# A change to a kernel

A Trainium2 kernel in raw Bass. Each change is traced through the code before it is run; then its result is given, and at the end why.

## The kernel

This version passes the check below. Parts that the changes do not touch are left out, as marked.

~~~python
from contextlib import ExitStack
import numpy as np
import concourse.bass as bass
from concourse import mybir
F32 = mybir.dt.float32
BF16 = mybir.dt.bfloat16
I32 = mybir.dt.int32
ALU = mybir.AluOpType
ACT = mybir.ActivationFunctionType
AX = mybir.AxisListType
P = 128
T = 2048
NT = T // P
TB = 4
BL = TB * P
NB = T // BL
H = 16
D = P // H
EPS = 1e-5
FF = 512
FC = FF // P
# ... lines 22 to 24 left out
PACK = [
# ... lines 26 to 35 left out
    ("f_w1", FF), ("f_b1", FC), ("f_w2", FC * P),
# ... lines 37 to 47 left out
class Chain:
    def __init__(self, eng, sem, base=0):
        self.eng, self.sem, self.base, self.n = eng, sem, base, 0
# ... lines 51 to 53 left out
    def wait(self):
        self.eng.wait_ge(self.sem, self.base + self.n)
def alone(eng, M):
    eng.sem_inc(M.s_alone, 1)
class Scratch:
    def __init__(self, nc, ctx, layer):
        self.nc, self.ctx, self.layer, self.sems = nc, ctx, layer, []
        ctx.callback(self.clear)
    def clear(self):
        if self.sems:
            self.nc.clear_and_free_semaphores(self.sems)
            self.nc.all_engine_barrier()
    def sb(self, name, shape, dt=F32):
        return self.ctx.enter_context(self.nc.sbuf_tensor(f"{self.layer}_{name}", shape, dt))
    def ps(self, name, shape, dt=F32):
        return self.ctx.enter_context(self.nc.psum_tensor(f"{self.layer}_{name}", shape, dt))
    def sem(self, name):
        self.sems.append(self.nc.alloc_semaphore(f"{self.layer}_{name}"))
        return self.sems[-1]
def norm_stats(dve, M, own, src, st, mv, eps=EPS):
    for j in range(TB):
        own(dve.bn_stats(st[:, j, :], src(j)))
    own.wait()
    dve.memset(M.spare[:, 0:1], 0.0)
    for j in range(TB):
        own(dve.bn_aggr(mv[:, j, :], st[:, j, :]))
    own.wait()
    return own(dve.tensor_scalar(mv[:, :, 1], mv[:, :, 1], eps, None, ALU.add))
def norm_apply(dve, own, src, mv, rstd, dst):
# ... lines 83 to 89 stand in the diff
        self.out = S.sb(name + "_out", [P, TB, P])
        self.var = S.sem(name + "_var_ready")
# ... lines 92 to 98 stand in the diff
        dve.wait_ge(self.inv, i + 1)
        norm_apply(dve, own, src, self.mv, self.rstd, self.out)
        own.wait()
    def dve(self, dve, M, own, src, i):
        self.stats(dve, M, own, src)
        self.apply(dve, own, src, i)
    def pool(self, pool, M, i):
        pool.wait_ge(self.var, i + 1)
        pool.tensor_tensor(self.rstd[:, :], self.mv[:, :, 1], M.mhalf[:, 0:TB], ALU.pow).then_inc(self.inv, 1)
def turn(pe, M, dst, src):
    for j in range(TB):
        last = pe.transpose(dst[:, j * P:(j + 1) * P], src[:, j, :], M.eye)
    return last
class Front:
    def __init__(self, S, pad=0, hT=None):
        self.norm = Norm(S, "front")
        self.pad = pad
        self.hT = hT if hT is not None else S.sb("hT", [P, pad + BL])
        self.bank = S.ps("front_bank", [P, BL])
        self.turned = S.sem("front_turned")
        self.ready = S.sem("front_ready")
    def stats(self, dve, M, own, i):
        self.norm.stats(dve, M, own, lambda j: M.X[:, i * TB + j, :])
    def apply(self, dve, M, own, i, after=None):
        if after is not None:
            dve.wait_ge(self.turned, after)
        self.norm.apply(dve, own, lambda j: M.X[:, i * TB + j, :], i)
        dve.sem_inc(self.norm.done, 1)
    def dve(self, dve, M, own, i):
        self.stats(dve, M, own, i)
        self.apply(dve, M, own, i)
    def pool(self, pool, M, i):
        self.norm.pool(pool, M, i)
    def pe(self, pe, M, i):
        pe.wait_ge(self.norm.done, i + 1)
        turn(pe, M, self.bank, self.norm.out).then_inc(self.turned, 1)
    def act(self, act, i, dst=None):
        act.wait_ge(self.turned, i + 1)
# ... lines 137 to 144 stand in the diff
        self.norm.stats(dve, M, own, y)
    def apply(self, dve, M, own, y, i):
        self.norm.apply(dve, own, y, i)
        own(dve.tensor_tensor(M.X[:, bass.ts(i, TB), :], M.X[:, bass.ts(i, TB), :], self.norm.out[:, :, :], ALU.add))
        own.wait()
        dve.sem_inc(self.norm.done, 1)
    def dve(self, dve, M, own, y, i):
        self.stats(dve, M, own, y, i)
        self.apply(dve, M, own, y, i)
    def pool(self, pool, M, i):
        self.norm.pool(pool, M, i)
def blocks(eng, body, last=NB):
# ... lines 157 to 167 stand in the diff
    ctx = M.ctx
    M.W = ctx.enter_context(nc.sbuf_tensor("weights", [P, NW], F32))
    M.X = ctx.enter_context(nc.sbuf_tensor("x", [P, NT, P], F32))
    M.rows = ctx.enter_context(nc.sbuf_tensor("rows", [1, len(ROWS) * P], F32))
    M.ones = ctx.enter_context(nc.sbuf_tensor("ones", [1, P], F32))
    M.eyeb = ctx.enter_context(nc.sbuf_tensor("eyeb", [P, P], BF16))
    M.mhalf = ctx.enter_context(nc.sbuf_tensor("mhalf", [P, NT], F32))
    M.causal = ctx.enter_context(nc.sbuf_tensor("causal", [P, P], BF16))
    M.spare = ctx.enter_context(nc.sbuf_tensor("spare", [P, 1], F32))
    M.s_first = ctx.enter_context(nc.semaphore("first_loads"))
    M.s_rest = ctx.enter_context(nc.semaphore("other_loads"))
    M.s_alone = ctx.enter_context(nc.semaphore("waits_passed"))
    s_const = ctx.enter_context(nc.semaphore("constants"))
    M.w = lambda name, a=0, n=None: M.W[:, AT[name][0] + a:AT[name][0] + (AT[name][1] if n is None else a + n)]
    M.row = lambda name: M.rows[0:1, ROWS.index(name) * P:(ROWS.index(name) + 1) * P]
    M.eye = M.w("eye")
    cuts = [0, AT["m_ln1w"][0], AT["c_in"][0], AT["t_q"][0], NW]
    N_FIRST = 16 * 3
    M.N_REST = 16 * (2 + len(cuts) - 2)
# ... lines 187 to 212 left out
def head_mix(nc, M):
    with ExitStack() as ctx:
        S = Scratch(nc, ctx, "l0")
        front, tail = Front(S), Tail(S)
        qkvP = [S.ps(f"qkvP{k}", [P, 3 * P]) for k in range(2)]
        oP = S.ps("oP", [P, BL])
        yP = S.ps("yP", [P, TB, P])
# ... lines 220 to 238 left out
        PER = 59
        with nc.Block() as block:
# ... lines 241 to 244 left out
            def _(pe):
                def products(i, tiles):
                    for j in tiles:
                        if not (isinstance(i, int) and i * TB + j < 2):
                            pe.wait_ge(s_qkv, i * TB + j - 1)
                        pe.matmul(qkvP[j % 2][:, :], front.hT[:, j * P:(j + 1) * P], M.w("l0_qkv"),
# ... lines 251 to 255 left out
                def body(i, more):
# ... lines 257 to 262 left out
                    for j in range(TB):
                        pe.matmul(yP[:, j, :], oT[:, j * P:(j + 1) * P], M.w("l0_proj"), start=True, stop=False)
                        last = pe.matmul(yP[:, j, :], M.ones[0:1, :], M.row("l0_bproj"), start=False, stop=True)
                    last.then_inc(tail.y, 1)
# ... lines 267 to 269 left out
            def _(act):
                def evacuate(i, j):
# ... lines 272 to 274 left out
                    act.copy(qkv[:, j % 2, :], qkvP[j % 2][:, :]).then_inc(s_qkv, 1)
# ... lines 276 to 282 left out
                def body(i, more):
# ... lines 284 to 292 left out
                    act.copy(oT[:, :], oP[:, :]).then_inc(s_oT, 1)
# ... lines 294 to 296 left out
            def _(pool):
                def body(i, first, more):
                    for j in range(TB):
                        if j == 1 and not first:
                            tail.pool(pool, M, i - 1)
# ... lines 302 to 317 left out
                tail.pool(pool, M, NB - 1)
            @block.vector
            def _(dve):
                def scores(own, i, j):
# ... lines 322 to 333 left out
                    own(dve.tensor_tensor(s3, s3, mx[:, :].rearrange("p (h a) -> p h a", a=1).broadcast_to([P, H, H]), ALU.subtract))
# ... lines 335 to 348 left out
                y = lambda j: yP[:, j, :]
                def body(i, first, more, base):
                    own = Chain(dve, own_dve, base)
                    scores(own, i, 0)
                    if not first:
                        tail.stats(dve, M, own, y, i - 1)
                    scores(own, i, 1)
                    if not first:
                        tail.apply(dve, M, own, y, i - 1)
# ... lines 358 to 375 left out
                with dve.Fori(1, NB - 1) as i:
                    assert body(i, False, True, n + (i - 1) * PER) == PER
                n += (NB - 2) * PER
                n += body(NB - 1, False, False, n)
                tail.dve(dve, M, Chain(dve, own_dve, n), y, NB - 1)
GH = 4
# ... lines 382 to 389 left out
        S = Scratch(nc, ctx, "l1")
        M.U = S.sb("u", [P, NT, P])
# ... lines 392 to 404 left out
def rotary_qkv(nc, M):
    with ExitStack() as ctx:
        S = Scratch(nc, ctx, "l1a")
        outer, inner = Norm(S, "outer"), Norm(S, "inner")
        turnP = S.ps("turnP", [P, BL])
        qkvP = [S.ps(f"qkvP{k}", [P, 3 * P]) for k in range(2)]
        hT = S.sb("hT", [P, 2 + BL])
# ... lines 412 to 430 left out
        PER = 63
        with nc.Block() as block:
# ... lines 433 to 451 left out
            def _(act):
                def begin(i):
                    act.wait_ge(s_hist, i + 1)
                    act.wait_ge(s_turned, i + 1)
                    act.activation(hT[:, 2:2 + BL], turnP[:, :], ACT.Identity, scale=M.w("m_ln1w"), bias=M.w("m_ln1b")).then_inc(s_hT, 1)
                def body(i, first, more):
                    def slots(j):
# ... lines 459 to 461 left out
                        act.copy(k4[:, :, 0:3, :], p4)
                        act.copy(k4[:, :, 3:5, :], p4[:, :, 0:2, :])
                        act.copy(k4[:, :, 5:6, :], p4[:, :, 0:1, :]).then_inc(s_putk, 1)
                    for j in range(TB):
# ... lines 466 to 468 left out
                        act.copy(M.V[:, i * TB + j, :, :], qkvP[j % 2][:, 2 * P:3 * P].rearrange("p (h d) -> p h d", h=H))
                        act.copy(qk[:, j % 2, :], qkvP[j % 2][:, 0:2 * P]).then_inc(s_qk, 1)
# ... lines 471 to 518 left out
            def _(dve):
                x_tile = lambda i: lambda j: M.X[:, i * TB + j, :]
                outer_tile = lambda j: outer.out[:, j, :]
                def between(own, i):
                    outer.apply(dve, own, x_tile(i), i)
                    own(dve.tensor_copy(M.U[:, bass.ts(i, TB), :] if not isinstance(i, int) else M.U[:, i * TB:i * TB + TB, :], outer.out[:, :, :]))
                    inner.stats(dve, M, own, outer_tile)
                def finish(own, i, after=None):
                    if after is not None:
# ... lines 528 to 530 left out
                def tile(own, i, j, first):
# ... lines 532 to 541 left out
                    own(dve.tensor_tensor(r4[:, :, 0, :], t14[:, :, 0, :], t24[:, :, 0, :], ALU.subtract))
# ... lines 543 to 551 left out
                    own(dve.tensor_tensor(rot[:, 1, :], rot[:, 0, :], pj[:, 0, :], ALU.subtract))
# ... lines 553 to 555 left out
                    own(dve.tensor_tensor(pj[:, 2, :], rot[:, 1, :], pj[:, 1, :], ALU.subtract))
# ... lines 557 to 596 left out
def attention(nc, M):
# ... lines 598 to 645 left out
    with ExitStack() as ctx:
        S = Scratch(nc, ctx, "l1b")
        bank = [S.ps(f"ring{k}", [P, BL]) for k in range(RING)]
# ... lines 649 to 673 left out
        s_y = S.sem("o_normalised")
# ... lines 675 to 678 left out
        def tensor_step(pe, s, g, base):
            items = merged(firsts if s is not None else [], seconds if g is not None else [])
            banks, count = ring(items), {}
            k, n, u, e, f = 0, 0, 0, 0, 0
            def take(it):
                b, before = banks[it]
                if before is not None:
                    pe.wait_ge(s_max if before[0] == U_ else s_tfree, count[before])
# ... lines 687 to 690 left out
            for it in items:
                if it[0] == T_:
                    t = it[1]
                    tP = take(it)
                    for w in range(4):
                        src = (M.Ks if w < 2 else M.Qs)[:, t, bass.ds(s * GH + 2 * (w % 2), 2), :]
# ... lines 697 to 700 left out
                elif it[0] == Q_:
# ... lines 702 to 704 left out
                    for w in range(4):
                        src = M.Qs[:, 2 * it[1] + w % 2, bass.ds(g * GH + 2 * (w // 2), 2), :]
# ... lines 707 to 710 left out
                elif it[0] == U_:
                    _, t, h, c = it
                    if h == 0 and c == 0:
                        pe.wait_ge(s_tfree, count[(T_, t)])
# ... lines 715 to 724 left out
                elif it[0] == E_:
# ... lines 726 to 730 left out
                    if kt == 0 and p == 0:
                        pe.wait_ge(s_tfree, count[(Q_, 2 * qc + 1)])
# ... lines 733 to 763 left out
        def scalar_step(act, s, g, base):
# ... lines 765 to 767 left out
            for it in items:
# ... lines 769 to 797 left out
                elif it[0] == R_:
                    act.wait_ge(s_pv, g * NEX + e)
                    act.copy(OT[:, :], oP[:, :]).then_inc(s_oT, 1)
                elif it[0] == N_:
                    act.wait_ge(s_y, g * NB + n + 1)
                    act.wait_ge(s_tfull, base + k + 1)
                    tP = bank[banks[it][0]]
                    act.copy(OK[:, :, :, :], tP[:, :].rearrange("p (t h r) -> p t h r", t=TB, h=GH)).then_inc(s_tfree, 1)
                    k += 1
                    n += 1
        OWN = 6
        base_of = lambda s: TURNS_A + (s - 1) * (TURNS_A + TURNS_B)
        def vector_step(dve, s, g, base, ownbase):
# ... lines 811 to 815 left out
            def normalise(qc, turns, _):
# ... lines 817 to 819 left out
                dve.tensor_tensor(M.Y[:, TB * qc:TB * qc + TB, bass.ds(g * GH, GH), :], OK[:, :, :, 0:D],
                                  rec[:, :, :, :].broadcast_to([P, TB, GH, D]), ALU.mult).then_inc(s_y, 1)
# ... lines 822 to 837 left out
            if s is not None:
# ... lines 839 to 847 left out
                own(dve.tensor_tensor(nm[:, 1, :, :], nm[:, 0, :, :], slot(0), ALU.subtract))
# ... lines 849 to 851 left out
                own(dve.tensor_tensor(nm[:, 2, :, :], nm[:, 1, :, :], slot(1), ALU.subtract))
# ... lines 853 to 859 left out
        def pool_step(pool, s, g):
            if s is not None:
                if g is not None:
# ... lines 863 to 865 left out
        with nc.Block() as block:
# ... lines 867 to 881 left out
            def _(dve):
                dve.memset(mx[:, :, :, :], -3.0e38).then_inc(own_dve, 1)
                dve.sem_inc(s_y, 1)
                dve.wait_ge(own_dve, 1)
                n = 1 + vector_step(dve, 0, None, 0, 1)
                PER = OWN + NB
                with dve.Fori(1, NG) as s:
                    assert vector_step(dve, s, s - 1, base_of(s), n + (s - 1) * PER) == PER
                vector_step(dve, None, NG - 1, base_of(NG), n + (NG - 1) * PER)
# ... lines 891 to 901 left out
def project(nc, M):
    with ExitStack() as ctx:
        S = Scratch(nc, ctx, "l1c")
        tP = [S.ps(f"tP{k}", [P, BL]) for k in range(2)]
        yP = [S.ps(f"yP{k}", [P, TB, P]) for k in range(2)]
        hT = S.sb("headsT", [P, BL])
# ... lines 908 to 911 left out
        s_y = S.sem("product_in_psum")
        s_u = S.sem("u_updated")
        s_e = S.sem("expert_weights_loaded")
        with nc.Block() as block:
# ... lines 916 to 926 left out
            def _(pe):
                with pe.Fori(0, NB) as i:
# ... lines 929 to 931 left out
                    for j in range(TB):
                        last = pe.matmul(yP[0][:, j, :], hT[:, j * P:(j + 1) * P], M.w("m_proj"), start=True, stop=True)
                    last.then_inc(s_y, 1)
                    pe.wait_ge(s_u, i + 1)
            @block.scalar
            def _(act):
                with act.Fori(0, NB) as i:
                    act.wait_ge(s_t, i + 1)
                    act.copy(hT[:, :], tP[0][:, :]).then_inc(s_hT, 1)
            @block.vector
            def _(dve):
                with dve.Fori(0, NB) as i:
                    dve.wait_ge(s_y, i + 1)
                    u = M.U[:, bass.ts(i, TB), :]
                    dve.tensor_tensor(u, u, yP[0][:, :, :], ALU.add).then_inc(s_u, 1)
def experts(nc, M):
    with ExitStack() as ctx:
        S = Scratch(nc, ctx, "l1d")
        inner, tail = Norm(S, "inner"), Tail(S)
        turnP = S.ps("turnP", [P, BL])
        gP = [S.ps(f"gP{k}", [P, BL]) for k in range(2)]
        vP = [S.ps(f"vP{k}", [P, BL]) for k in range(2)]
        yP = [S.ps(f"yP{k}", [P, TB, P]) for k in range(2)]
        hT = S.sb("hT", [P, BL])
# ... lines 956 to 968 left out
        s_a = S.sem("act_ready")
        s_y = S.sem("expert_in_psum")
        s_acc = S.sem("expert_added")
        own_dve = S.sem("own_dve")
        N_FRONT = 13
        N_TAIL = 14
        PER = 26 + N_FRONT + N_TAIL
        wv = lambda n: M.E[:, n:n + P]
        u_tile = lambda i: lambda j: M.U[:, i * TB + j, :]
        with nc.Block() as block:
            @block.tensor
            def _(pe):
# ... lines 981 to 983 left out
                def logits(i):
                    pe.wait_ge(s_hT, i + 1)
                    for j in range(TB):
                        last = pe.matmul(turnP[:, j * NE:(j + 1) * NE], hT[:, j * P:(j + 1) * P], M.w("m_router"), start=True, stop=True)
                    last.then_inc(s_lg, 1)
                def body(i, more):
                    def down(e):
                        pe.wait_ge(s_a, (i * NE + e) * FC + FC)
                        if e >= 2:
                            pe.wait_ge(s_acc, i * NE + e - 1)
                        for j in range(TB):
                            for c in range(FC):
                                last = pe.matmul(yP[e % 2][:, j, :], a[:, e % 2, c, j * P:(j + 1) * P],
                                                 M.E[:, WV + (e * FC + c) * P:WV + (e * FC + c + 1) * P], start=(c == 0), stop=(c == FC - 1))
                        last.then_inc(s_y, 1)
                    for e in range(NE):
                        for c in range(FC):
                            n = e * FC + c
                            if n >= 2:
                                pe.wait_ge(s_a, i * NE * FC + n - 1)
                            pe.matmul(gP[n % 2][:, :], wv(e * 2 * FF + c * P), hT[:, :], start=True, stop=True)
                            pe.matmul(vP[n % 2][:, :], wv(e * 2 * FF + FF + c * P), hT[:, :], start=True, stop=True).then_inc(s_gP, 1)
# ... lines 1006 to 1012 left out
                    if more:
                        logits(i + 1)
                        pe.wait_ge(s_a, i * NE * FC + NE * FC)
# ... lines 1016 to 1020 left out
            def _(act):
                def begin(i):
                    act.wait_ge(s_turned, i + 1)
                    act.activation(hT[:, :], turnP[:, :], ACT.Identity, scale=M.w("m_ln2w"), bias=M.w("m_ln2b")).then_inc(s_hT, 1)
                def body(i, more):
                    for n in range(NE * FC):
                        act.wait_ge(s_gP, i * NE * FC + n + 1)
                        if n >= 2:
                            act.wait_ge(s_a, i * NE * FC + n - 1)
                        act.activation(sg[:, n % 2, :], gP[n % 2][:, :], ACT.Silu).then_inc(s_sg, 1)
                    if more:
                        begin(i + 1)
                        act.wait_ge(s_a, i * NE * FC + NE * FC)
# ... lines 1034 to 1036 left out
            def _(pool):
                inner.pool(pool, M, 0)
                inner.pool(pool, M, 1)
                with pool.Fori(1, NB - 1) as i:
                    tail.pool(pool, M, i - 1)
                    inner.pool(pool, M, i + 1)
                tail.pool(pool, M, NB - 2)
                tail.pool(pool, M, NB - 1)
            @block.vector
            def _(dve):
                def add(own, i, e):
                    dve.wait_ge(s_y, i * NE + e + 1)
                    for j in range(TB):
                        u = M.U[:, i * TB + j, :]
                        own(dve.scalar_tensor_tensor(u, yP[e % 2][:, j, :], pick[:, j, e:e + 1], u, ALU.mult, ALU.add))
                    own.wait()
                    dve.sem_inc(s_acc, 1)
                def routes(own, i):
# ... lines 1055 to 1065 left out
                    for e in range(1, NE):
                        own(dve.tensor_tensor(pick[:, :, e], hit[:, :, e], left[:, (e - 1) % 2, :], ALU.mult))
                        own.wait()
                        if e + 1 < NE:
                            own(dve.tensor_tensor(left[:, e % 2, :], left[:, (e - 1) % 2, :], pick[:, :, e], ALU.subtract))
                            own.wait()
                def body(i, first, more, base):
                    own = Chain(dve, own_dve, base)
                    for e in range(NE):
                        for c in range(FC):
                            n = e * FC + c
                            if e == 1 and c == 2 and not first:
                                tail.stats(dve, M, own, u_tile(i - 1), i - 1)
                            if e == 2 and c == 0 and not first:
                                tail.apply(dve, M, own, u_tile(i - 1), i - 1)
# ... lines 1081 to 1087 left out
                            if e >= 2 and c == 0:
                                dve.wait_ge(s_y, i * NE + e - 1)
                            dve.tensor_tensor(a[:, e % 2, c, :], sg[:, n % 2, :], vP[n % 2][:, :], ALU.mult).then_inc(s_a, 1)
# ... lines 1091 to 1095 left out
                    dve.sem_inc(tail.y, 1)
# ... lines 1097 to 1102 left out
                with dve.Fori(1, NB - 1) as i:
                    assert body(i, False, True, n + (i - 1) * PER) == PER
                n += (NB - 2) * PER
                n += body(NB - 1, False, False, n)
                tail.dve(dve, M, Chain(dve, own_dve, n), u_tile(NB - 1), NB - 1)
def long_conv(nc, M):
    G = 8
    PADW = CK - 4
    with ExitStack() as ctx:
        S = Scratch(nc, ctx, "l2")
        front, tail = Front(S, pad=3), Tail(S)
        zP = [S.ps(f"zP{k}", [P, BL]) for k in range(2)]
        cP = [S.ps(f"cP{k}", [P, BL]) for k in range(2)]
        yP = S.ps("yP", [P, TB, P])
# ... lines 1117 to 1134 left out
        FRONT = 13
        PER = 29
        with nc.Block() as block:
            @block.tensor
            def _(pe):
                pe.wait_ge(s_set, 5)
                front.pe(pe, M, 0)
                def body(i, more):
                    pe.wait_ge(front.ready, i + 1)
                    for n in range(G):
                        if n >= 2:
                            pe.wait_ge(s_z, i * G + n - 1)
                        for a in range(4):
                            last = pe.matmul(zP[n % 2][32 * a:32 * a + 32, :], M.w("c_in", 32 * n, 32),
                                             front.hT[:, 3 - a:3 - a + BL], start=True, stop=True)
# ... lines 1150 to 1161 left out
                    for j in range(TB):
                        for half in range(2):
                            pe.matmul(yP[:, j, :], ga[:, half, j * P:(j + 1) * P], M.w("c_out", half * P, P),
                                      start=(half == 0), stop=False)
                        last = pe.matmul(yP[:, j, :], M.ones[0:1, :], M.row("c_bout"), start=False, stop=True)
                    last.then_inc(tail.y, 1)
                blocks(pe, body)
            @block.scalar
            def _(act):
# ... lines 1171 to 1174 left out
                def body(i, more):
                    for n in range(G):
                        act.wait_ge(s_zP, i * G + n + 1)
                        act.activation(z[:, n, PADW:PADW + BL], zP[n % 2][:, :], ACT.Identity,
                                       bias=M.w("c_inb", n, 1)).then_inc(s_z, 1)
                    for half in range(2):
                        act.wait_ge(s_cP, i * 2 + half + 1)
                        act.activation(th[:, half, :], cP[half][:, :], ACT.Tanh, scale=0.5, bias=hb[:, half:half + 1]).then_inc(s_th, 1)
# ... lines 1183 to 1188 left out
            def _(pool):
                pool.memset(z[:, :, 0:PADW], 0.0).then_inc(s_set, 1)
                pool.memset(front.hT[:, 0:3], 0.0).then_inc(s_set, 1)
# ... lines 1192 to 1198 left out
                def body(i, more):
# ... lines 1200 to 1203 left out
                    pool.tensor_copy(front.hT[:, 0:3], front.hT[:, BL:BL + 3]).then_inc(s_hist, 1)
# ... lines 1205 to 1214 left out
                    tail.pool(pool, M, i)
                blocks(pool, body)
            @block.vector
            def _(dve):
# ... lines 1219 to 1221 left out
                own = Chain(dve, own_dve)
                front.dve(dve, M, own, 0)
                assert own.n == FRONT
                def body(i, more):
                    own = Chain(dve, own_dve, FRONT + i * PER)
                    if more:
                        front.stats(dve, M, own, i + 1)
                        front.apply(dve, M, own, i + 1, after=i + 1)
                    for half in range(2):
                        dve.wait_ge(s_th, i * 2 + half + 1)
                        own(dve.tensor_scalar(sg[:, half, :], th[:, half, :], 0.5, 0.5, ALU.mult, ALU.add))
                    own.wait()
                    for half, b in ((0, "c_ba"), (1, "c_bb")):
                        dve.scalar_tensor_tensor(ga[:, half, :], cP[half][:, :], M.w(b), sg[:, 1 - half, :],
                                                 ALU.add, ALU.mult).then_inc(s_ga, 1)
                    tail.dve(dve, M, own, lambda j: yP[:, j, :], i)
                    assert own.n == PER - (0 if more else FRONT), own.n
                blocks(dve, body)
STEPS = 5
# ... lines 1241 to 1255 stand in the diff
        s_y = S.sem("product_in_psum")
# ... lines 1257 to 1272 stand in the diff
                        for c in range(FC):
                            last = pe.matmul(yP[:, j, :], a[:, c, j * P:(j + 1) * P], M.w(w_out, c * P, P),
                                             start=(c == 0), stop=(spiking and c == FC - 1))
                        if not spiking:
                            last = pe.matmul(yP[:, j, :], M.ones[0:1, :], M.row("f_b2"), start=False, stop=True)
                    last.then_inc(s_y if spiking else tail.y, 1)
                    if more:
                        front.pe(pe, M, i + 1)
                front.pe(pe, M, 0)
                blocks(pe, body)
            @block.scalar
            def _(act):
                def body(i, more):
# ... lines 1286 to 1303 stand in the diff
                    own = Chain(dve, own_dve, FRONT + i * PER)
# ... lines 1305 to 1336 stand in the diff
                            front.apply(dve, M, own, i + 1, after=i + 1)
                        tail.dve(dve, M, own, lambda j: yP[:, j, :], i)
                    dve.sem_inc(s_yfree, 1)
                    assert own.n == PER - (0 if more else FRONT), own.n
                dve.sem_inc(s_yfree, 1)
                own = Chain(dve, own_dve)
                front.dve(dve, M, own, 0)
                assert own.n == FRONT
                blocks(dve, body)
def spiking_layer(nc, M):
    feed_forward(nc, M, "l3", "s_fc", "s_proj", True)
def last_layer(nc, M):
    feed_forward(nc, M, "l7", "f_w1", "f_w2", False)
def surprise_memory(nc, M):
    with ExitStack() as ctx:
        S = Scratch(nc, ctx, "l4")
        front, tail = Front(S), Tail(S)
        bank = [S.ps(f"bank{k}", [P, BL]) for k in range(3)]
        yP = S.ps("yP", [P, TB, P])
        q, k_, g, dec = (S.sb(n, [P, BL]) for n in ("q", "k", "surprise", "decay"))
        half = S.sb("tanh_half", [P, BL])
        m1 = S.sb("m1", [32, BL])
        hb = S.sb("half_bias", [P, 1])
        u = S.sb("u", [P, 2, BL])
        st = S.sb("state", [P, 2, BL])
# ... lines 1362 to 1369 left out
        r = S.sb("relu", [P, 2, BL])
# ... lines 1371 to 1385 left out
        s_y = S.sem("y_in_sbuf")
# ... lines 1387 to 1391 left out
        s_hP = S.sem("hidden_in_psum")
        s_r = S.sem("relu_ready")
        s_a = S.sem("act_ready")
# ... lines 1395 to 1397 left out
        FRONT = 13
        FIRST, PER = 2 + FRONT, 64
        with nc.Block() as block:
            @block.tensor
            def _(pe):
                def body(i, more):
                    pe.wait_ge(front.ready, i + 1)
                    hT = front.hT[:, :]
                    pe.matmul(bank[0][0:32, :], M.w("g_m1"), hT, start=True, stop=True).then_inc(s_m1P, 1)
                    pe.matmul(bank[1][:, :], M.w("g_k"), hT, start=True, stop=True).then_inc(s_kP, 1)
                    pe.matmul(bank[2][:, :], M.w("g_q"), hT, start=True, stop=True).then_inc(s_qP, 1)
                    pe.wait_ge(s_m1, i + 1)
                    pe.matmul(bank[0][:, :], M.w("g_m2")[0:32, :], m1[:, :], start=True, stop=True).then_inc(s_gP, 1)
                    pe.wait_ge(s_k, i + 1)
                    pe.wait_ge(s_q, i + 1)
                    for j in range(D):
                        if j >= 2:
                            pe.wait_ge(s_u, i * D + j - 1)
                        pe.matmul(bank[1 + j % 2][:, :], M.w("g_v", j * P, P), hT, start=True, stop=True).then_inc(s_vP, 1)
                    pe.wait_ge(s_prod, i * D + D)
                    for t in range(TB):
                        for j in range(D):
                            last = pe.matmul(yP[:, t, :], prod[:, j, t * P:(t + 1) * P], M.w("g_proj", j * P, P),
# ... lines 1421 to 1427 left out
                    for c in range(FC):
                        if c >= 2:
                            pe.wait_ge(s_a, i * FC + c - 1)
                        pe.matmul(bank[1 + c % 2][:, :], M.w("g_fc", c * P, P), ynT[:, :], start=True, stop=True).then_inc(s_hP, 1)
                    pe.wait_ge(s_a, i * FC + FC)
                    for t in range(TB):
                        for c in range(FC):
                            last = pe.matmul(yP[:, t, :], a[:, c, t * P:(t + 1) * P], M.w("g_cp", c * P, P),
# ... lines 1436 to 1440 left out
            def _(act):
                act.activation(hb[:, :], M.w("g_bm2"), ACT.Copy, scale=0.5).then_inc(own_act, 1)
                act.wait_ge(own_act, 1)
                def body(i, more):
                    act.wait_ge(s_m1P, i + 1)
                    act.activation(m1[:, :], bank[0][0:32, :], ACT.Relu, bias=M.w("g_bm1")[0:32, :]).then_inc(s_m1, 1)
                    act.wait_ge(s_qP, i + 1)
                    act.copy(q[:, :], bank[2][:, :]).then_inc(s_q, 1)
                    act.wait_ge(s_gP, i + 1)
                    act.activation(half[:, :], bank[0][:, :], ACT.Tanh, scale=0.5, bias=hb[:, :]).then_inc(s_g, 1)
                    act.wait_ge(s_yP, i + 1)
                    act.copy(y[:, :, :], yP[:, :, :]).then_inc(s_y, 1)
# ... lines 1453 to 1455 left out
                    act.copy(ynT[:, :], bank[0][:, :]).then_inc(s_ynT, 1)
                    for c in range(FC):
                        act.wait_ge(s_hP, i * FC + c + 1)
                        if c >= 2:
                            act.wait_ge(s_a, i * FC + c - 1)
                        act.activation(r[:, c % 2, :], bank[1 + c % 2][:, :], ACT.Relu).then_inc(s_r, 1)
# ... lines 1462 to 1464 left out
            def _(pool):
                front.pool(pool, M, 0)
                def body(i, more):
                    for j in range(D):
                        pool.wait_ge(s_st, i * D + j + 1)
                        pool.tensor_tensor(prod[:, j, :], q[:, :], st[:, j % 2, :], ALU.mult).then_inc(s_prod, 1)
# ... lines 1471 to 1474 left out
                    tail.pool(pool, M, i)
                blocks(pool, body)
            @block.vector
            def _(dve):
# ... lines 1479 to 1484 left out
                def body(i, more):
                    own = Chain(dve, own_dve, i * PER + FIRST)
# ... lines 1487 to 1495 left out
                    for j in range(D):
# ... lines 1497 to 1502 left out
                        own(dve.tensor_tensor_scan(st[:, j % 2, :], dec[:, :], u[:, j % 2, :], last_state[:, j:j + 1], ALU.mult, ALU.add))
                        own.wait()
                        dve.sem_inc(s_st, 1)
                        own(dve.tensor_copy(last_state[:, j:j + 1], st[:, j % 2, BL - 1:BL]))
# ... lines 1507 to 1509 left out
                    dve.wait_ge(s_y, i + 1)
# ... lines 1511 to 1514 left out
                    own(dve.tensor_scalar(ms[:, 1, :], ms[:, 0, :], 1.0 / P, float(np.finfo(np.float32).eps), ALU.mult, ALU.add))
# ... lines 1516 to 1522 left out
                    for c in range(FC):
                        dve.wait_ge(s_r, i * FC + c + 1)
                        dve.tensor_tensor(a[:, c, :], r[:, c % 2, :], bank[1 + c % 2][:, :], ALU.mult).then_inc(s_a, 1)
                    dve.wait_ge(s_mlp, i + 1)
                    own(dve.tensor_tensor(out[:, :, :], y[:, :, :], yP[:, :, :], ALU.add))
                    own.wait()
                    dve.sem_inc(tail.y, 1)
                    tail.dve(dve, M, own, lambda j: out[:, j, :], i)
                    assert own.n == PER - (0 if more else FRONT), own.n
                blocks(dve, body)
def channel_mix(nc, M):
    with ExitStack() as ctx:
        S = Scratch(nc, ctx, "l5")
        front, tail = Front(S, pad=1), Tail(S)
        kP = S.ps("kP", [P, BL])
        rP = S.ps("rP", [P, TB, P])
        vP = S.ps("vP", [P, TB, P])
# ... lines 1540 to 1543 left out
        relu = S.sb("relu", [P, BL])
# ... lines 1545 to 1553 left out
        s_r = S.sem("tanh_ready")
# ... lines 1555 to 1557 left out
        FRONT = 13
        FIRST, PER = 3 + FRONT, 33
        with nc.Block() as block:
# ... lines 1561 to 1577 left out
            def _(act):
                def body(i, more):
                    act.wait_ge(s_kP, i + 1)
                    act.activation(relu[:, :], kP[:, :], ACT.Relu).then_inc(s_relu, 1)
                    act.wait_ge(s_rP, i + 1)
                    act.activation(half[:, :, :], rP[:, :, :], ACT.Tanh, scale=0.5).then_inc(s_r, 1)
# ... lines 1584 to 1589 left out
            def _(pool):
                norms(pool, M, front, tail)
            @block.vector
            def _(dve):
# ... lines 1594 to 1597 left out
                first(dve.memset(front.hT[:, 0:1], 0.0))
# ... lines 1599 to 1602 left out
                def body(i, more):
                    own = Chain(dve, own_dve, i * PER + FIRST)
                    dve.wait_ge(front.ready, i + 1)
                    for k, dst in ((0, xr), (1, xk)):
                        own(dve.tensor_scalar(now[:, k, :], front.hT[:, 1:1 + BL], mu[k], None, ALU.mult))
                        own.wait()
                        own(dve.scalar_tensor_tensor(dst[:, :], front.hT[:, 0:BL], rest[:, k:k + 1], now[:, k, :], ALU.mult, ALU.add))
                    own.wait()
                    dve.sem_inc(s_mix, 1)
                    dve.tensor_copy(front.hT[:, 0:1], front.hT[:, BL:BL + 1]).then_inc(s_keep, 1)
# ... lines 1613 to 1616 left out
                    dve.tensor_tensor(ka[:, :], relu[:, :], kP[:, :], ALU.mult).then_inc(s_ka, 1)
                    dve.wait_ge(s_r, i + 1)
# ... lines 1619 to 1623 left out
                    dve.sem_inc(tail.y, 1)
                    tail.dve(dve, M, own, lambda j: y[:, j, :], i)
                    assert own.n == PER - (0 if more else FRONT), own.n
# ... lines 1627 to 1633 left out
def test_time_mlp(nc, M):
    with ExitStack() as ctx:
        S = Scratch(nc, ctx, "l6")
        M.hT = S.sb("hT_all", [P, T])
        M.kT = S.sb("kT_all", [P, T])
        M.vT = S.sb("vT_all", [P, T])
        M.M1 = S.sb("M1_all", [P, T])
        M.Kt = S.sb("K_all", [P, T])
        M.W1, M.W2h, M.W2T = (S.sb(n, [P, P]) for n in ("W1", "W2_half", "W2T"))
        M.before4, M.before2 = S.sb("before4", [P, P]), S.sb("before2", [P, P])
        M.b1, M.b2 = S.sb("b1", [P, 1]), S.sb("b2", [P, 1])
# ... lines 1645 to 1647 left out
def keys_and_values(nc, M):
    with ExitStack() as ctx:
        S = Scratch(nc, ctx, "l6a")
        front = Front(S)
        kvP = [S.ps(f"kvP{k}", [P, BL]) for k in range(2)]
        gramP = S.ps("gramP", [P, TB, P])
        keyP = S.ps("keyP", [P, BL])
# ... lines 1655 to 1662 left out
        PER = 13
        with nc.Block() as block:
            @block.tensor
            def _(pe):
                front.pe(pe, M, 0)
                def body(i, more):
                    pe.wait_ge(front.ready, i + 1)
                    for n in range(2):
                        last = pe.matmul(kvP[n][:, :], M.w("t_kv", n * P, P), front.hT[:, :], start=True, stop=True)
# ... lines 1672 to 1687 left out
            def _(act):
                block_of = lambda x, i: x[:, i * BL:(i + 1) * BL] if isinstance(i, int) else x[:, bass.ds(i * BL, BL)]
                def begin(i):
                    act.wait_ge(front.turned, i + 1)
                    act.copy(block_of(M.hT, i), front.bank[:, :])
                    front.act(act, i)
                def body(i, more):
                    act.wait_ge(s_kvP, i + 1)
                    act.copy(k4[:, :], kvP[0][:, :]).then_inc(s_k, 1)
                    act.copy(block_of(M.kT, i), kvP[0][:, :])
                    if more:
                        begin(i + 1)
                    act.copy(block_of(M.vT, i), kvP[1][:, :])
                    act.wait_ge(s_keyP, i + 1)
                    act.copy(block_of(M.Kt, i), keyP[:, :]).then_inc(s_key, 1)
# ... lines 1703 to 1709 left out
            def _(dve):
# ... lines 1711 to 1716 left out
                def body(i, more):
                    own = Chain(dve, own_dve, i * PER + n)
                    if more:
                        front.stats(dve, M, own, i + 1)
                        front.apply(dve, M, own, i + 1, after=i + 1)
                        assert own.n == PER, own.n
# ... lines 1723 to 1728 left out
def learn(nc, M):
    with ExitStack() as ctx:
        S = Scratch(nc, ctx, "l6b")
        hTP, hP, oP, gP, aaP, eeP, etP, dP = (S.ps(n, [P, BL]) for n in ("hTP", "hP", "oP", "gP", "aaP", "eeP", "etP", "dP"))
# ... lines 1733 to 1744 left out
        sem = lambda n: S.sem(n)
# ... lines 1746 to 1748 left out
        s_hP = sem("h_in_psum")
# ... lines 1750 to 1796 left out
        class Step:
            def __init__(self, c, it, NI, n0, k0, q0, p, buf=0, first=False, last=False):
                self.n = n0 + c * NI + it
                self.k = k0 + c * (NI - 1) + it
                self.q = q0 + c * (NI - 1) + it - 1
                self.p, self.first, self.last = p, first, last
                self.ae = ae[buf]
# ... lines 1804 to 1810 left out
        def tensor_pass(pe, NI, n0, k0, q0, c0):
            def body(s, c=None):
                if s.first:
                    pe.transpose(b_(hP), hb[:, :], M.eye).then_inc(s_hP, 1)
                else:
                    pe.wait_ge(s_G, s.n)
                    pe.matmul(b_(hTP), G4[:, :], M1[:, :], start=False, stop=True).then_inc(s_hT, 1)
                    pe.matmul(b_(hP), M1[:, :], G4[:, :], start=False, stop=True).then_inc(s_hP, 1)
# ... lines 1819 to 1855 left out
        def scalar_pass(act, NI, n0, k0, q0, c0):
            def body(s, c=None):
# ... lines 1858 to 1863 left out
                act.wait_ge(s_hP, s.n + 1)
                act.activation(tt[:, :], b_(hP), ACT.Tanh, scale=0.5).then_inc(s_tt, 1)
                if s.first:
                    act.wait_ge(s_d1, c0 + c + 1)
                    act.copy(M1[:, :], M.M1[:, bass.ts(c, P)])
                    act.copy(Kt[:, :], M.Kt[:, bass.ts(c, P)]).then_inc(s_m1, 1)
                act.wait_ge(s_et, s.n + 1)
                act.copy(E[:, :], b_(etP)).then_inc(s_E, 1)
# ... lines 1872 to 1874 left out
        def vector_pass(dve, NI, n0, k0, q0, c0):
            def body(s, c=None):
                aT, eT = s.ae[:, 0, :], s.ae[:, 1, :]
                if s.first:
                    dve.wait_ge(s_h0, c0 + c + 1)
                    dve.tensor_scalar(hb[:, :], b_(hTP), M.b1[:, :], None, ALU.add).then_inc(s_hb, 1)
                    dve.tensor_scalar(bv[:, :], M.vT[:, bass.ts(c, P)], M.b2[:, :], -GS, ALU.subtract, ALU.mult).then_inc(s_bv, 1)
# ... lines 1882 to 1885 left out
                dve.scalar_tensor_tensor(A2[:, s.p, :], tt[:, :], 1.0, b_(hP), ALU.add, ALU.mult).then_inc(s_A, 1)
                dve.wait_ge(s_A, s.n + 1)
                dve.scalar_tensor_tensor(w[:, :], tt[:, :], 1.0, A2[:, s.p, :], ALU.subtract, ALU.mult).then_inc(s_w, 1)
# ... lines 1889 to 1893 left out
                dve.scalar_tensor_tensor(z[:, :], tt[:, :], 2.0, w[:, :], ALU.mult, ALU.subtract).then_inc(s_z, 1)
# ... lines 1895 to 1914 left out
        def pool_pass(pool, NI, n0, k0, q0, c0):
            pool.wait_ge(s_set, 1 if n0 == 0 else 2)
            with pool.Fori(0, NCH) as c:
                own = (c0 + c) * POOL_CH
                pool.wait_ge(s_e, n0 + c * NI + NI)
                pool.tensor_tensor(diff0[:, :, :], ae[1][:, :, :], ae[0][:, :, :], ALU.subtract).then_inc(own_pool, 1)
                pool.tensor_tensor(diff[:, :, :], ae[2][:, :, :], ae[1][:, :, :], ALU.subtract).then_inc(own_pool, 1)
# ... lines 1922 to 2006 left out
def answer(nc, M):
    with ExitStack() as ctx:
        S = Scratch(nc, ctx, "l6c")
        tail = Tail(S)
        qP, hP, oP = (S.ps(n, [P, BL]) for n in ("qP", "hP", "oP"))
        yP = S.ps("yP", [P, TB, P])
# ... lines 2013 to 2015 left out
        s_hP = S.sem("hidden_in_psum")
# ... lines 2017 to 2021 left out
        PER = 14
        with nc.Block() as block:
            @block.tensor
            def _(pe):
                def query(i):
                    hT = M.hT[:, i * BL:(i + 1) * BL] if isinstance(i, int) else M.hT[:, bass.ds(i * BL, BL)]
                    pe.matmul(qP[:, :], M.w("t_q"), hT, start=True, stop=True).then_inc(s_qP, 1)
                def body(i, more):
                    pe.wait_ge(s_q, i + 1)
                    pe.matmul(hP[:, :], M.W1[:, :], q[:, :], start=True, stop=True).then_inc(s_hP, 1)
# ... lines 2032 to 2039 left out
                    last.then_inc(tail.y, 1)
# ... lines 2041 to 2043 left out
            def _(act):
                def query(i):
                    act.wait_ge(s_qP, i + 1)
                    act.copy(q[:, :], qP[:, :]).then_inc(s_q, 1)
                def body(i, more):
                    act.wait_ge(s_hP, i + 1)
                    act.activation(hs[:, :], hP[:, :], ACT.Silu, bias=M.b1[:, :]).then_inc(s_h, 1)
# ... lines 2051 to 2053 left out
                    act.activation(yT[:, :], oP[:, :], ACT.Identity, scale=2.0, bias=M.b2[:, :]).then_inc(s_yT, 1)
# ... lines 2055 to 2070 left out
        M = Mem()
        M.ctx = ctx
        M.experts_w = experts_w
# ... lines 2074 to 2144 left out
~~~

## The check

Each version is built for the chip and then run in the instruction-level simulator with its race detector on. The run must end, and the outputs must be finite and agree with the reference within bounds. A version can fail by a data race, a semaphore race, a deadlock, NaN or inf, wrong values, a read of memory that it has not written, or a refusal by the build. The simulator fills memory that was never written with NaN and refuses most reads of bytes that still belong to an earlier tile.

## Change 1, to the kernel above

~~~diff
--- before.py
+++ after.py
@@ -83,7 +83,8 @@
     for j in range(TB):
         own(dve.tensor_scalar(dst[:, j, :], src(j), mv[:, j, 0:1], rstd[:, j:j + 1], ALU.subtract, ALU.mult))
 class Norm:
-    def __init__(self, S, name):
+    def __init__(self, S, name, eps=EPS):
+        self.eps = eps
         self.st = S.sb(name + "_st", [P, TB, 6])
         self.mv = S.sb(name + "_mv", [P, TB, 2])
         self.rstd = S.sb(name + "_rstd", [P, TB])
@@ -92,7 +93,7 @@
         self.inv = S.sem(name + "_rstd_ready")
         self.done = S.sem(name + "_normalised")
     def stats(self, dve, M, own, src):
-        norm_stats(dve, M, own, src, self.st, self.mv)
+        norm_stats(dve, M, own, src, self.st, self.mv, self.eps)
         own.wait()
         dve.sem_inc(self.var, 1)
     def apply(self, dve, own, src, i):
@@ -137,8 +138,8 @@
         dst = self.hT[:, self.pad:self.pad + BL] if dst is None else dst
         act.copy(dst, self.bank[:, :]).then_inc(self.ready, 1)
 class Tail:
-    def __init__(self, S):
-        self.norm = Norm(S, "tail")
+    def __init__(self, S, eps=EPS):
+        self.norm = Norm(S, "tail", eps)
         self.y = S.sem("y_ready")
     def stats(self, dve, M, own, y, i):
         dve.wait_ge(self.y, i + 1)
@@ -157,11 +158,13 @@
     with eng.Fori(0, last - 1) as i:
         body(i, True)
     body(last - 1, False)
-def norms(pool, M, front, tail):
+def norms(pool, M, front, tail, between=None):
     front.pool(pool, M, 0)
     def body(i, more):
         if more:
             front.pool(pool, M, i + 1)
+        if between is not None:
+            between(i)
         tail.pool(pool, M, i)
     blocks(pool, body)
 def load(nc, M, x, w, rows, causal):
@@ -1241,15 +1244,18 @@
 def feed_forward(nc, M, layer, w_in, w_out, spiking):
     with ExitStack() as ctx:
         S = Scratch(nc, ctx, layer)
-        front, tail = Front(S), Tail(S)
-        hP = [S.ps(f"hP{k}", [P, BL]) for k in range(2)]
+        front, tail = Front(S), Tail(S, EPS * STEPS ** 2 if spiking else EPS)
+        hP = [S.ps(f"hP{k}", [P, BL]) for k in range(FC)]
         yP = S.ps("yP", [P, TB, P])
-        r = S.sb("relu", [P, 2, BL])
+        r = S.sb("relu", [P, FC, BL])
         a = S.sb("act", [P, FC, BL])
+        mem = S.sb("membrane", [P, 2, BL])
+        spk = S.sb("spike", [P, 2, BL])
+        cnt = S.sb("count", [P, TB, P])
         cur = S.sb("current", [P, BL])
-        mem = S.sb("membrane", [P, 2, BL])
-        spk = S.sb("spike", [P, BL])
-        cnt = S.sb("count", [P, 2, TB, P])
+        s_cur = S.sem("current_ready")
+        s_spk = S.sem("spike_ready")
+        s_cnt = S.sem("spike_counted")
         s_hP = S.sem("hidden_in_psum")
         s_r = S.sem("relu_ready")
         s_a = S.sem("act_ready")
@@ -1257,16 +1263,14 @@
         own_dve = S.sem("own_dve")
         s_yfree = S.sem("product_used")
         FRONT = 13
-        PER = 47 if spiking else 27
+        PER = 41 if spiking else 27
         with nc.Block() as block:
             @block.tensor
             def _(pe):
                 def body(i, more):
                     pe.wait_ge(front.ready, i + 1)
                     for c in range(FC):
-                        if c >= 2:
-                            pe.wait_ge(s_a, i * FC + c - 1)
-                        pe.matmul(hP[c % 2][:, :], M.w(w_in, c * P, P), front.hT[:, :], start=True, stop=True).then_inc(s_hP, 1)
+                        pe.matmul(hP[c][:, :], M.w(w_in, c * P, P), front.hT[:, :], start=True, stop=True).then_inc(s_hP, 1)
                     pe.wait_ge(s_a, i * FC + FC)
                     pe.wait_ge(s_yfree, i + 1)
                     for j in range(TB):
@@ -1286,18 +1290,26 @@
                     for c in range(FC):
                         act.wait_ge(s_hP, i * FC + c + 1)
                         if spiking:
-                            if c >= 2:
-                                act.wait_ge(s_a, i * FC + c - 1)
-                            act.activation(r[:, c % 2, :], hP[c % 2][:, :], ACT.Relu).then_inc(s_r, 1)
+                            act.activation(r[:, c, :], hP[c][:, :], ACT.Relu).then_inc(s_r, 1)
                         else:
-                            act.activation(a[:, c, :], hP[c % 2][:, :], ACT.Relu, bias=M.w("f_b1", c, 1)).then_inc(s_a, 1)
+                            act.activation(a[:, c, :], hP[c][:, :], ACT.Relu, bias=M.w("f_b1", c, 1)).then_inc(s_a, 1)
+                    if spiking:
+                        act.wait_ge(s_y, i + 1)
+                        act.copy(cur[:, :], yP[:, :, :].rearrange("p j f -> p (j f)")).then_inc(s_cur, 1)
                     if more:
                         front.act(act, i + 1)
                 front.act(act, 0)
                 blocks(act, body)
             @block.gpsimd
             def _(pool):
-                norms(pool, M, front, tail)
+                def counts(i):
+                    c = cnt[:, :, :].rearrange("p j f -> p (j f)")
+                    for n in range(1, STEPS - 1):
+                        pool.wait_ge(s_spk, i * (STEPS - 1) + n + 1)
+                        if n >= 2:
+                            pool.wait_ge(s_cnt, i * (STEPS - 2) + n - 1)
+                        pool.tensor_tensor(c, c, spk[:, n % 2, :], ALU.add).then_inc(s_cnt, 1)
+                norms(pool, M, front, tail, counts if spiking else None)
             @block.vector
             def _(dve):
                 def body(i, more):
@@ -1305,32 +1317,37 @@
                     if spiking:
                         for c in range(FC):
                             dve.wait_ge(s_r, i * FC + c + 1)
-                            dve.tensor_tensor(a[:, c, :], r[:, c % 2, :], hP[c % 2][:, :], ALU.mult).then_inc(s_a, 1)
+                            dve.tensor_tensor(a[:, c, :], r[:, c, :], hP[c][:, :], ALU.mult).then_inc(s_a, 1)
                         if more:
                             front.stats(dve, M, own, i + 1)
                             front.apply(dve, M, own, i + 1, after=i + 1)
                         dve.wait_ge(s_y, i + 1)
                         y = yP[:, :, :].rearrange("p j f -> p (j f)")
-                        c2 = [cnt[:, k, :, :].rearrange("p j f -> p (j f)") for k in range(2)]
-                        own(dve.tensor_copy(cur[:, :], y))
-                        own(dve.tensor_copy(mem[:, 0, :], y))
+                        c = cnt[:, :, :].rearrange("p j f -> p (j f)")
+                        m0, m1 = mem[:, 0, :], mem[:, 1, :]
+                        own(dve.tensor_scalar(c, y, 1.0, None, ALU.is_gt))
+                        dve.wait_ge(s_cur, i + 1)
+                        own(dve.scalar_tensor_tensor(m1, y, 0.9, cur[:, :], ALU.mult, ALU.add))
                         own.wait()
-                        own(dve.tensor_scalar(c2[0], mem[:, 0, :], 1.0, None, ALU.is_gt))
-                        own.wait()
+                        dve.sem_inc(s_spk, 1)
                         for n in range(1, STEPS):
-                            s = c2[0] if n == 1 else spk[:, :]
-                            own(dve.scalar_tensor_tensor(mem[:, 1, :], mem[:, 0, :], 0.9, cur[:, :], ALU.mult, ALU.add))
+                            former = c if n == 1 else spk[:, (n - 1) % 2, :]
+                            if n > 1:
+                                own(dve.scalar_tensor_tensor(m1, m0, 0.9, cur[:, :], ALU.mult, ALU.add))
+                                own.wait()
+                            own(dve.tensor_tensor(m0, m1, former, ALU.subtract))
                             own.wait()
-                            own(dve.tensor_tensor(mem[:, 0, :], mem[:, 1, :], s, ALU.subtract))
+                            if n > 2:
+                                dve.wait_ge(s_cnt, i * (STEPS - 2) + n - 2)
+                            own(dve.tensor_scalar(spk[:, n % 2, :], m0, 1.0, None, ALU.is_gt))
                             own.wait()
-                            own(dve.tensor_scalar(spk[:, :], mem[:, 0, :], 1.0, None, ALU.is_gt))
-                            own.wait()
-                            own(dve.tensor_tensor(c2[n % 2], c2[(n - 1) % 2], spk[:, :], ALU.add))
-                        own.wait()
-                        own(dve.tensor_scalar(c2[1], c2[(STEPS - 1) % 2], 1.0 / STEPS, None, ALU.mult))
+                            if n < STEPS - 1:
+                                dve.sem_inc(s_spk, 1)
+                        dve.wait_ge(s_cnt, i * (STEPS - 2) + STEPS - 2)
+                        own(dve.tensor_tensor(c, c, spk[:, (STEPS - 1) % 2, :], ALU.add))
                         own.wait()
                         dve.sem_inc(tail.y, 1)
-                        tail.dve(dve, M, own, lambda j: cnt[:, 1, j, :], i)
+                        tail.dve(dve, M, own, lambda j: cnt[:, j, :], i)
                     else:
                         if more:
                             front.stats(dve, M, own, i + 1)
~~~

### Trace

1. Hunks in diff order.
- `Norm` gains `eps`, stored as `self.eps`; `stats` passes it to `norm_stats`; `Tail` forwards its own `eps`.
- `norms` gains `between`, called in the Pool body before `tail.pool`.
- `feed_forward` buffers: `hP` goes from 2 to `FC` = 4 banks, `r` from 2 to 4 slots, `spk` from 1 to 2 slots, `cnt` from 2 slots to 1. New semaphores are `s_cur`, `s_spk`, `s_cnt`. The spiking `PER` goes from 47 to 41.
- PE loses its `s_a` wait for c >= 2 and writes `hP[c]`.
- ACT loses its `s_a` wait, and when spiking copies `yP` into `cur`.
- Pool runs `counts`, three in-place adds into `cnt`.
- DVE compares `y` directly, builds `m1` from PSUM, alternates `spk` slots, adds only the last spike itself, and drops the 1/STEPS scale.

2. Does `PER` agree? Front is 4 + 4 + 1 + 4 = 13. Tail is 9 + 4 + 1 = 14. The middle holds the first `is_gt` and the first `m1`, making 2. Trip n=1 adds 2, and n=2, 3, 4 add 3 each, making 9. The last add is 1. The sum is 13 + 14 + 2 + 2 + 9 + 1 = 41, as the assertion asks. The last block gives 28 = 41 - 13.

3. Bank count: `front_bank`, four `hP` and `yP`, each 2 KiB, make 6 of 8. SBUF grows by 4 KiB for `r` and 2 KiB for `spk`, less 2 KiB for `cnt`. The total cannot be formed because NW is not printed.

4. Can PE overwrite `hP[c]` in block i+1 too early? In block i it runs `pe.wait_ge(s_a, i * FC + FC)` before the output matmuls. At i=0 that is 4, at i=1 it is 8. Spiking, each `s_a` increment sits on DVE's product that reads `hP[c]`, itself behind `s_r`. Non-spiking, it sits on ACT's read. The readers are therefore done. The removed ACT wait guarded `r`: ACT's next write of `r[:, c, :]` follows `s_hP` of block i+1, which follows the same `s_a` wait. Both removals hold.

5. Is `a` still being read by PE when it is rewritten? When spiking, DVE passed `dve.wait_ge(s_y, i + 1)` in block i, and `s_y` is on the last output matmul. When not spiking, ACT waits for an `s_hP` increment from a matmul queued after those output matmuls, and the Trainium skill's TensorE page says matmuls complete in program order.

6. Semaphore values for the spikes. DVE increments `s_spk` once before the loop and at n=1, 2, 3, four per block. Pool waits for `i * 4 + n + 1`: at i=0, 2, 3, 4; at i=1, 6, 7, 8; at i=3, 14, 15, 16. Pool increments `s_cnt` three times per block. DVE waits at n=3 for 3i+1, at n=4 for 3i+2, and before the last add for 3i+3. All values are reachable, and each semaphore has one incrementing engine.

7. The `spk` slots. n=1 writes slot 1, n=2 slot 0, n=3 slot 1, n=4 slot 0. The write at n=3 needs Pool's n=1 read finished, given by 3i+1. The write at n=4 needs Pool's n=2 read, given by 3i+2. Next block's n=1 write follows 3i+3. DVE's own reads of the former spike end at the `own.wait()` after the subtraction.

8. `cnt` sharing. DVE reads `c` as `former` at n=1, and finishes before the `s_spk` increment that lets Pool write it. Pool's adds are separated by `if n >= 2: pool.wait_ge(s_cnt, ...)`. DVE's last add waits for all three. The next block's `is_gt` follows the tail's `own.wait()`, so its overwrite is ordered.

9. Arithmetic. Formerly mem0 = y, mem1 = 0.9·mem0 + cur, mem0 = mem1 - spike. Now `m1` = 0.9·y + `cur` with `cur` = y, then the same recurrence. The count is five times the former mean, its variance 25 times, and `EPS * STEPS ** 2` is 25·EPS, so the normalised values match.

10. Could the engines block each other? DVE does front(i+1), then waits on `s_y`. Pool does front(i+1), counts(i), tail(i) in that order. PE's output product needs `s_a` and `s_yfree`, with one initial increment, and not front(i+1). ACT waits on `s_y`, copies, then takes front(i+1), whose transpose PE issues after the product. No cycle appears.

11. Operand rules: Pool's add has only SBUF operands. `scalar_tensor_tensor(m1, y, 0.9, cur[:, :], ...)` has one PSUM tensor input. The ACT copy of contiguous `yP` into fp32 SBUF is legal.

12. What orders the two readers of `yP`? ACT: `act.wait_ge(s_y, i + 1)`, then `act.copy(cur[:, :], yP...)` with `s_cur`. DVE: `dve.wait_ge(s_y, i + 1)`, then `own(dve.tensor_scalar(c, y, 1.0, None, ALU.is_gt))`, and only afterwards `dve.wait_ge(s_cur, i + 1)`. At i=0 both waits are met by the same increment, 1. DVE's front work is already behind it or overlaps PE's product, and ACT is idle after its last `Relu`. Both engines can start a 512-column read of all 128 partitions of one bank together. The page on PSUM in the Trainium skill says that VectorE and ScalarE accesses to one bank and quadrant at once raise a collision, read against read included, with wrong data returned.

13. Does a later line close it? The `s_cur` wait protects only the second DVE read, the one producing `m1`. Nothing makes ACT wait for the `is_gt`, and nothing makes the `is_gt` wait for ACT. The same pair recurs at i=1, 2, 3. The previous code read `yP` here only from DVE, so the exposure is new.

14. Is `yP` safe against PE's next write? The closing `dve.sem_inc(s_yfree, 1)` follows both DVE reads and the `s_cur` wait. PE waits for i+2 before writing, and `cur` is protected through the same chain.

15. Weighing: counts, slots, values and progress all close. The remaining fault is the unordered ACT and DVE read of the `yP` bank after one shared `s_y` increment. It should be reported as a bank conflict if the detector treats two reads as conflicting, as the chip does. If it only tracks writes, the version would pass. The forecast is a PSUM bank conflict in the first spiking block.

Verdict before the run: it fails with a data race (chance of passing: 42 in 100).

### Result

The version failed with a data race.

~~~text
PsumBankConflict: PSUM bank conflict (core 0): Activation READ(l3_yP) and the earlier DVE READ(l3_yP) both use PSUM bank 5, partitions 0-31, and nothing orders them: the earlier instruction is DVE instruction #1663 and engine Activation is only synchronized with DVE instructions through #1648.
Prior Instruction I-9675 : DVE TensorScalarPtr wait:S[l3_product_in_psum]>=R[DVE_tmp_9607] out=[dt.float32@l3_count_set:[[512, 128], [1, 512]]] in=[dt.float32@l3_yP_set:[[512, 128], [1, 512]], 1] op0=AluOpType.is_gt reverse0=False op1=AluOpType.bypass reverse1=False apply_transpose=False is_tensor_scalar_addr=False is_scalar_tensor_tensor=False is_tensor_tensor_scan=False negate_second_output=False  update:S[l3_own_dve]++1
Current Instruction I-9491 : ACT TensorCopy wait:S[l3_product_in_psum]>=R[Activation_tmp_9488] out=[dt.float32@l3_current_set:[[512, 128], [1, 512]]] in=[dt.float32@l3_yP_set:[[512, 128], [1, 512]]]  update:S[l3_current_ready]++1
~~~

## Trying a fix

Step 12 found this: DVE #1663, the `is_gt` on `l3_yP`, and ACT's copy into `l3_current` share bank 5. Activation's knowledge of DVE ends at #1648. The existing `s_cur` wait must precede both DVE reads, not only the one that produces `m1`.

~~~diff
--- before.py
+++ after.py
@@ -1326,6 +1326,6 @@
                         c = cnt[:, :, :].rearrange("p j f -> p (j f)")
                         m0, m1 = mem[:, 0, :], mem[:, 1, :]
+                        dve.wait_ge(s_cur, i + 1)
                         own(dve.tensor_scalar(c, y, 1.0, None, ALU.is_gt))
-                        dve.wait_ge(s_cur, i + 1)
                         own(dve.scalar_tensor_tensor(m1, y, 0.9, cur[:, :], ALU.mult, ALU.add))
                         own.wait()
~~~

ACT's copy now completes before either DVE read of `yP` starts, and its next copy lies behind `s_yfree` and the next `s_y`. The swap adds no increment, no memory and no own count, so `PER` stays 41. ACT needs nothing from DVE between its `s_y` wait and its copy, so no cycle arises. What remains is a fault hidden behind the first, in the Pool counting or the SBUF total; both look sound. Chance of passing: 93 in 100.

The patched version passed the check.

The run confirms that the patched version passes; it was not run on a chip. The patch cures the fault: DVE's two reads of `yP` now both follow ACT's copy, and ACT's copy in the next block still waits for a product behind `s_yfree`. It gives up only the overlap of the `is_gt` with that copy, which was the conflict. The printed `hP` reads are already ordered through `s_r`.

## Why change 1 failed

The deciding rule stands on the Trainium skill's PSUM page: VectorE and ScalarE may not access one bank and quadrant at once, even if both only read. Before the change DVE alone read `yP` here, through both `tensor_copy` calls, so its queue kept the reads apart. On a chip the page reports `PSUM_COLLISION`, status 1004 and mostly wrong data for readers that overlap.

The trace in hindsight. Step 12 decided it, and step 13 rightly adds that the `s_cur` wait covered only the `m1` read. The result settles the doubt of step 15: the detector does count two reads as a conflict. For the chip the PSUM page had already settled it.

The pass of the patched version bears out steps 2, 6 and 10: `PER` is 13 + 14 + 2 + 2 + 9 + 1 = 41, and each block has four `s_spk` and three `s_cnt` increments. The SBUF total of step 3 rests on the unprinted NW; the build went far enough to simulate.

To carry over. When a change adds a second engine as a reader of a PSUM tile, check that its read is ordered against every access by the other engine to the same bank and quadrant, reads included, not only against the write and the last read.
